# A change to a kernel

A Trainium2 kernel in raw Bass. Each change is traced through the code before it is run; then its result is given, and at the end why.

## The inputs

From the reference program:

~~~python
kernel_name = 'mk_conv_preact_d1_conv_nchw256_r2_e9e849'
_drawn_inputs = setup_inputs
def setup_inputs(seed: int=0):
    np.random.seed(seed)
    _w = jnp.asarray
    def _rec_inputs():
        import jax
        import jax.numpy as jnp
        _gk = jax.random.key(seed)
        x = -8.268e-05 + 0.9999 * jax.random.normal(jax.random.fold_in(_gk, 1), (4, 128, 112, 112), jnp.float32)
        return x
    x = _rec_inputs()
    def _L0_conv_setup():
        import jax, jax.numpy as jnp
        import numpy as np
        WS = 7
        HEADS = 8
        SHIFT = WS // 2
        key = jax.random.key(seed)
        k1, k2, k3 = jax.random.split(key, 3)
        B, C, H, W = (4, 128, 112, 112)
        x = jax.random.normal(k1, (B, C, H, W), dtype=jnp.float32)
        w_qkv = jax.random.normal(k2, (3 * C, C), dtype=jnp.float32) * (1.0 / np.sqrt(C))
        b_qkv = jax.random.normal(k3, (3 * C,), dtype=jnp.float32) * 0.02
        return {'x': x, 'w_qkv': w_qkv, 'b_qkv': b_qkv}
    _L0_conv_all = _L0_conv_setup()
    _L0_conv_in = {k: v for k, v in _L0_conv_all.items() if k in ('w_qkv', 'b_qkv')}
    del _L0_conv_all
    return {'x': x, 'L0_conv_w_qkv': _L0_conv_in['w_qkv'], 'L0_conv_b_qkv': _L0_conv_in['b_qkv']}
def setup_inputs(seed=0):
    import zlib
    import numpy as np
    out = dict(_drawn_inputs(seed))
    spreads = {}
    factors = {}
    for name, (base, spread) in spreads.items():
        noise = np.random.default_rng([zlib.crc32(name.encode()), seed]).standard_normal(out[name].shape)
        drawn = base * np.exp(spread * noise) if base else spread * noise
        out[name] = jnp.asarray(drawn.astype(out[name].dtype))
    for name, factor in factors.items():
        out[name] = (out[name] * factor).astype(out[name].dtype)
    return out
~~~

## The kernel

This version passes the check below. Parts that the changes do not touch are left out, as marked.

~~~python
import numpy as np
import concourse.bass as bass
from concourse import mybir
from contextlib import ExitStack
B, C, H, W = 4, 128, 112, 112
WS, SHIFT, HEADS, GN_GROUPS = 7, 3, 8, 32
HD = C // HEADS
PER = C // GN_GROUPS
EPS = 1e-5
TOK = WS * WS
BANDS = H // WS
NW = W // WS
GW = NW // 2
GT = GW * TOK
HP = HEADS // 2
PC = 2 * HD
QP = TOK + 1
ROWS2 = 2 * QP
PITCH = 64
PAIRS = GW // 2
BAND = WS * W
SLOTS = 2 * BANDS
GROUPS = B * BANDS * 2
STAT = 448
CHUNKS = H * W // STAT
Q_LEN = GW * ROWS2
Q_PAD = 128 - ROWS2
PIECES = 7
NEWTON = 3
X_SCALE, W_SCALE = 2.0, 64.0
R_SCALE = 64.0
def window_attention(nc, x, w_qkv, b_qkv, out):
    f32, f16, bf16, i32 = mybir.dt.float32, mybir.dt.float16, mybir.dt.bfloat16, mybir.dt.int32
    ALU, ACT, AX = mybir.AluOpType, mybir.ActivationFunctionType, mybir.AxisListType
# ... lines 35 to 37 left out
    with ctx:
        def sb(name, shape, dt=f32):
            return ctx.enter_context(nc.sbuf_tensor(name, shape, dt))
        def sem(name):
            return ctx.enter_context(nc.semaphore(name))
# ... lines 43 to 48 left out
        q_masks = sb("q_masks", [C, 2, 2 * Q_LEN + Q_PAD], f16)
        neg_max = sb("neg_max", [ROWS2, 2, HP, GW])
        neg_halves = sb("neg_halves", [ROWS2, HP, 32], bf16)
        neg_rows = sb("neg_rows", [C, ROWS2], bf16)
# ... lines 53 to 85 left out
        exp_scale = sb("exp_scale", [C, 1])
# ... lines 87 to 90 left out
        g_sum, g_var, rs, rs_t = (sb(n, [C, 8]) for n in ("g_sum", "g_var", "rs", "rs_t"))
        half_bits = sb("half_bits", [C, 8], i32)
        agg = sb("agg", [C, 2])
        mean_c, rstd_c = sb("mean_c", [C, 32]), sb("rstd_c", [C, 32])
        shift_c = sb("shift_c", [C, 1])
        psum = ctx.enter_context(nc.psum_tensor("psum", [128, 8, 512], f32))
        ROW_BANKS, COL_BANKS, OUT_BANKS = slice(0, 2), slice(2, 4), slice(6, 8)
        NEG_BANK, SUM_BANK, QK_BANK, V_BANK, INV_BANK = 0, 3, 4, 5, 5
        PLACE = [w // 2 + PAIRS * (w % 2) for w in range(GW)]
        SPARE_SUM = slice(PAIRS * ROWS2, PAIRS * ROWS2 + TOK)
        SPARE = slice(PAIRS * ROWS2, (PAIRS + 1) * ROWS2)
        loaded0 = [sem(f"loaded_first_{n}") for n in range(PIECES)]
        loaded = [None] + [sem(f"loaded_image_{b}") for b in range(1, B)]
        w_loaded, stored = sem("w_loaded"), sem("stored")
        consts, sized, fitted = sem("consts"), sem("sized"), sem("fitted")
        line_loaded, line_ready = sem("line_loaded"), sem("line_ready")
# ... lines 107 to 109 left out
        stats_done, norm_ready = sem("stats_done"), sem("norm_ready")
        waited, waited_sp, waited_pe = sem("waited"), sem("waited_sp"), sem("waited_pe")
        xn_ready, x_high, x_split = sem("xn_ready"), sem("x_high"), sem("x_split")
        k_mm, q_mm, v_mm = sem("k_mm"), sem("q_mm"), sem("v_mm")
        k_evac, k_high, k_split = sem("k_evac"), sem("k_high"), sem("k_split")
        q_high, q_low, q_masked = sem("q_high"), sem("q_low"), sem("q_masked")
        row_mm = [sem("row_mm_0"), sem("row_mm_1")]
        max_done = [sem("max_done_0"), sem("max_done_1")]
        neg_high, neg_split, neg_mm, neg_ready = (sem(n) for n in ("neg_high", "neg_split", "neg_mm", "neg_ready"))
        col_mm = [sem("col_mm_0"), sem("col_mm_1")]
        exp_done = [sem("exp_done_0"), sem("exp_done_1")]
        v_evac, sum_mm, out_mm = sem("v_evac"), sem("sum_mm"), sem("out_mm")
        inv_done, inv_high, inv_split, inv_mm = (sem(n) for n in ("inv_done", "inv_high", "inv_split", "inv_mm"))
        even_done, join_done, mixed_done, add_done = (sem(n) for n in ("even_done", "join_done", "mixed_done", "add_done"))
        def wait(engine, semaphore, count):
            if not isinstance(count, int) or count > 0:
                engine.wait_ge(semaphore, count)
        def in_windows(flat, first, n):
            rows = flat.rearrange("p (r c) -> p r c", c=W)[:, :, first:first + n * WS]
            return rows.rearrange("p r (w c) -> p w r c", c=WS)
        def pieces(half):
            if half == 0:
                return [(0, GW, 0, WS, SHIFT)]
            first = SHIFT + GW * WS
            return [(0, GW - 1, 0, WS, first), (GW - 1, 1, 0, WS - SHIFT, W - (WS - SHIFT)), (GW - 1, 1, WS - SHIFT, SHIFT, 0)]
        def token_view(tokens, piece):
            w0, n, c0, nc_, _ = piece
            return tokens[:, w0:w0 + n, :].rearrange("p w (r c) -> p w r c", c=WS)[:, :, :, c0:c0 + nc_]
        def pixel_view(flat, piece):
            w0, n, c0, nc_, first = piece
            if n > 1:
                return in_windows(flat, first, n)
            rows = flat.rearrange("p (r c) -> p r c", c=W)[:, :, first:first + nc_]
            return rows.rearrange("p r (w c) -> p w r c", c=nc_)
        block = ctx.enter_context(nc.Block())
        @block.sync
        def _(sp):
            sp.dma_start(w_nat[:, :, :], w_qkv.rearrange("(j o) c -> o j c", j=3)).then_inc(w_loaded, 16)
            sp.dma_start(bias[:, :], b_qkv.rearrange("(j o) -> o j", j=3), allow_slow_non_contiguous=True).then_inc(w_loaded, 16)
            def load_rows(b, row, n, semaphore, slot_row):
                sp.dma_start(image[:, slot_row * W:(slot_row + n) * W],
                             x_v[b, :, row * W:(row + n) * W]).then_inc(semaphore, 16)
# ... lines 152 to 160 left out
            def store_band(b, y):
                t = b * BANDS + y
                sp.wait_ge(add_done, 2 * t + 2)
                sp.sem_inc(waited_sp, 1)
                at = (y & 1) * BAND
                top = (WS - SHIFT) * W
                src = stage[:, bass.ds(at, BAND)]
                sp.dma_start(out_v[bass.ds(b, 1), :, bass.ds((y * WS + SHIFT) * W, top)].rearrange("b c n -> c (b n)"),
                             src[:, 0:top]).then_inc(stored, 16)
                sp.dma_start(out_v[bass.ds(b, 1), :, bass.ds(((y + 1) & (BANDS - 1)) * BAND, BAND - top)]
                             .rearrange("b c n -> c (b n)"), src[:, top:BAND]).then_inc(stored, 16)
            def load_band(b_static, y):
                at = (b_static % 2) * BANDS * BAND + y * BAND
                top = (WS - SHIFT) * W
                slot = image[:, bass.ds(at, BAND)]
                sp.dma_start(slot[:, 0:top], x_v[b_static, :, bass.ds((y * WS + SHIFT) * W, top)]).then_inc(loaded[b_static], 16)
                sp.dma_start(slot[:, top:BAND], x_v[b_static, :, bass.ds(((y + 1) & (BANDS - 1)) * BAND, BAND - top)]
                             ).then_inc(loaded[b_static], 16)
            def wait_stored(b, y):
                sp.wait_ge(stored, 32 * (b * BANDS + y) + 32)
                sp.sem_inc(waited_sp, 1)
# ... lines 182 to 187 left out
            with sp.Fori(2, B) as b:
                with sp.Fori(0, BANDS) as y:
                    store_band(b, y)
                    wait_stored(b, y)
        def live(g):
            return not isinstance(g, int) or 0 <= g < GROUPS
        @block.gpsimd
        def _(pool):
            nc.gpsimd.memset(ident[:, :], 0.0).then_inc(pool_chain, 1)
            pool.wait_ge(pool_chain, 1)
            nc.gpsimd.affine_select(out=ident[:, :], in_=ident[:, :], compare_op=ALU.not_equal, fill=1.0, base=0,
                                    pattern=[[-1, C]], channel_multiplier=1).then_inc(ident_made, 1)
            pool.wait_ge(sized, 1)
            nc.gpsimd.partition_all_reduce(size_all[:, :], size[:, :], C, bass.bass_isa.ReduceOp.max).then_inc(sized, 1)
            nc.gpsimd.memset(same_head[:, :, :], 0.0).then_inc(consts, 1)
            pool.wait_ge(consts, 1)
            for c in range(HP):
                for e in range(2):
                    at = c * PC + e * HD
                    nc.gpsimd.memset(same_head[c * PC:(c + 1) * PC, e, at:at + HD], 1.0).then_inc(consts, 1)
                pool.wait_ge(consts, 2 * c + 3)
            nc.gpsimd.memset(k_hi[:, :, :, TOK:PITCH], 0.0).then_inc(consts, 1)
            nc.gpsimd.memset(k_lo[:, :, :, TOK:PITCH], 0.0).then_inc(consts, 1)
            nc.gpsimd.memset(q_halves[:, :, :, TOK:QP], 0.0).then_inc(consts, 1)
            nc.gpsimd.memset(q_masks[:, :, 2 * Q_LEN:], 0.0).then_inc(consts, 1)
            nc.gpsimd.memset(neg_halves[:, :, :], 0.0).then_inc(consts, 1)
            nc.gpsimd.memset(sum_rows[:, :, :, :, :, :], 0.0).then_inc(consts, 1)
            nc.gpsimd.memset(bias_rows[:, :], 0.0).then_inc(consts, 1)
            nc.gpsimd.memset(ones_rows[:, :, :], 0.0).then_inc(consts, 1)
            pool.wait_ge(consts, 17)
            for a in range(PAIRS):
                for e in range(2):
                    nc.gpsimd.memset(sum_rows[0:TOK, a, e, :, 2 * a, e], 1.0 / R_SCALE).then_inc(consts, 1)
            nc.gpsimd.memset(ones_rows[0:1, :, 0:TOK], 1.0).then_inc(consts, 1)
            pool.wait_ge(consts, 26)
            nc.gpsimd.memset(ones_rows[PC:PC + 1, :, 0:TOK], 1.0).then_inc(consts, 1)
            pool.wait_ge(consts, 27)
            for a in range(PAIRS):
                for e in range(2):
                    nc.gpsimd.memset(sum_rows[PITCH:PITCH + TOK, a, e, :, 2 * a + 1, e], 1.0 / R_SCALE).then_inc(consts, 1)
            pool.wait_ge(consts, 35)
            pool.wait_ge(w_scaled, 6)
            nc.gpsimd.tensor_tensor(w_lo[:, :, :], w_t[:, :, :], w_hi[:, :, :], ALU.subtract).then_inc(w_split, 1)
            def split_x(g, par):
                pool.wait_ge(xn_ready, g + 1)
                wait(pool, v_mm, g - 1)
                pool.sem_inc(waited, 1)
                nc.gpsimd.tensor_scalar(xn_hi[:, par, :, 0:TOK], xn[:, :, :], 1.0, 0.0, ALU.mult, ALU.add).then_inc(x_high, 1)
                pool.wait_ge(x_high, g + 1)
                nc.gpsimd.tensor_tensor(xn_lo[:, par, :, 0:TOK], xn[:, :, :], xn_hi[:, par, :, 0:TOK],
                                        ALU.subtract).then_inc(x_split, 1)
            def split_k(g, par):
                pool.wait_ge(k_evac, g + 1)
                wait(pool, col_mm[1], g - 1)
                pool.sem_inc(waited, 1)
                k = k32[:, :].rearrange("p (w k) -> p w k", k=TOK)
                nc.gpsimd.tensor_scalar(k_hi[:, par, :, 0:TOK], k, 1.0, 0.0, ALU.mult, ALU.add).then_inc(k_high, 1)
                pool.wait_ge(k_high, g + 1)
                nc.gpsimd.tensor_tensor(k_lo[:, par, :, 0:TOK], k, k_hi[:, par, :, 0:TOK], ALU.subtract).then_inc(k_split, 1)
            def split_max(g, par):
                pool.wait_ge(max_done[0], g + 1)
                pool.wait_ge(max_done[1], g + 1)
                wait(pool, neg_mm, g)
                pool.sem_inc(waited, 1)
                nc.gpsimd.tensor_scalar(neg_halves[:, :, 0:GW], neg_max[:, par, :, :], 1.0, 0.0, ALU.mult,
                                        ALU.add).then_inc(neg_high, 1)
                pool.wait_ge(neg_high, g + 1)
                nc.gpsimd.tensor_tensor(neg_halves[:, :, GW:2 * GW], neg_max[:, par, :, :], neg_halves[:, :, 0:GW],
                                        ALU.subtract).then_inc(neg_split, 1)
            def add_image(g, t, half):
                pool.wait_ge(mixed_done, g + 2)
                if half == 0:
                    wait(pool, stored, 32 * (t - 1))
                pool.sem_inc(waited, 1)
                at, st = (t & (SLOTS - 1)) * BAND, (t & 1) * BAND
                for piece in pieces(half):
                    last = nc.gpsimd.tensor_tensor(pixel_view(stage[:, bass.ds(st, BAND)], piece),
                                                   token_view(mixed[:, half, :, :], piece),
                                                   pixel_view(image[:, bass.ds(at, BAND)], piece), ALU.add)
                last.then_inc(add_done, 1)
            def step(g, n, par):
                if live(g - 1):
                    split_max(g - 1, 1 - par)
                if live(g - 3):
                    add_image(g - 3, n - 2 + par, 1 - par)
                if live(g + 2):
                    split_x(g + 2, par)
                if live(g + 1):
                    split_k(g + 1, 1 - par)
            for g in range(-2, 4):
                step(g, g // 2, g & 1)
            with pool.Fori(2, GROUPS // 2 - 1) as n:
                step(2 * n, n, 0)
                step(2 * n + 1, n, 1)
            for g in range(GROUPS - 2, GROUPS + 3):
                step(g, g // 2, g & 1)
        @block.scalar
        def _(act):
            act.wait_ge(ident_made, 1)
            nc.scalar.copy(ident16[:, :], ident[:, 0:ROWS2]).then_inc(copies_made, 1)
            act.wait_ge(picks_found, 1)
            nc.scalar.copy(pick_window[:, :, 0:TOK], window_of[:, :, None].broadcast_to([C, GW, TOK])).then_inc(picks_made, 1)
            act.wait_ge(fitted, 1)
            act.wait_ge(w_transposed, 1)
            for w in (w_hi, w_t):
                for n in range(3):
                    nc.scalar.activation(w[:, n, :], psum[:, QK_BANK, n * C:(n + 1) * C], ACT.Identity,
                                         scale=fit[:, n:n + 1]).then_inc(w_scaled, 1)
            act.wait_ge(picks_found, 2)
            for w in range(GW):
                nc.scalar.activation(pick_head[:, w, :], own_head[:, :], ACT.Identity,
                                     scale=slot_of[:, w:w + 1]).then_inc(picks_made, 1)
            def normalise(g, t, half):
                wait(act, x_split, g)
                at = (t & (SLOTS - 1)) * BAND
                for piece in pieces(half):
                    last = nc.scalar.activation(token_view(xn, piece), pixel_view(image[:, bass.ds(at, BAND)], piece),
                                                ACT.Identity, bias=shift_c[:, 0:1], scale=rstd_c[:, 0:1])
                last.then_inc(xn_ready, 1)
            def evac_k(g):
                act.wait_ge(k_mm, g + 1)
                wait(act, k_split, g)
                nc.scalar.activation(k32[:, :], psum[:, QK_BANK, 0:GT], ACT.Identity, bias=k_bias[:, 0:1]).then_inc(k_evac, 1)
            def evac_q(g):
                act.wait_ge(q_mm, g + 1)
                wait(act, q_masked, g)
                nc.scalar.activation(q_halves[:, 0, :, 0:TOK], psum[:, QK_BANK, 0:GT].rearrange("p (w q) -> p w q", q=TOK),
                                     ACT.Identity, bias=q_bias[:, 0:1]).then_inc(q_high, 1)
            def evac_neg(g):
                act.wait_ge(neg_mm, g + 1)
                wait(act, col_mm[1], g)
                nc.scalar.copy(neg_rows[:, :], psum[:, NEG_BANK, SPARE]).then_inc(neg_ready, 1)
            def exp(g, u):
                act.wait_ge(col_mm[u], g + 1)
                wait(act, out_mm, g)
                nc.scalar.activation(probs_t[:, 2 * u:2 * u + 2, :, :].rearrange("p h a q -> p h (a q)"),
                                     psum[:, COL_BANKS, 0:PAIRS * ROWS2], ACT.Exp, scale=exp_scale[:, 0:1]).then_inc(exp_done[u], 1)
            def evac_v(g, par):
                act.wait_ge(v_mm, g + 1)
                wait(act, out_mm, g - 1)
                nc.scalar.copy(v_rows[:, par, :, :].rearrange("p a d -> p (a d)"), psum[:, V_BANK, :]).then_inc(v_evac, 1)
            def high_inverse(g):
                act.wait_ge(inv_done, g + 1)
                wait(act, inv_split, g)
                nc.scalar.copy(inv_hi[:, :], inv32[:, :]).then_inc(inv_high, 1)
            def evac_even(g):
                act.wait_ge(out_mm, g + 1)
                wait(act, join_done, g + 1)
                even = psum[:, OUT_BANKS, :].rearrange("p s (a q) -> p s a q", a=PAIRS)[:, :, :, 0:TOK]
                nc.scalar.activation(even_out[:, :, :, :], even, ACT.Identity, scale=v_scale[:, 0:1]).then_inc(even_done, 1)
            def step(g, n, par):
                if live(g):
                    evac_q(g)
                if live(g + 2):
                    normalise(g + 2, n + 1, par)
                if live(g - 2):
                    evac_even(g - 2)
                    high_inverse(g - 2)
                if live(g - 1):
                    evac_neg(g - 1)
                if live(g):
                    evac_v(g, par)
                if live(g - 1):
                    exp(g - 1, 0)
                if live(g + 1):
                    evac_k(g + 1)
                if live(g - 1):
                    exp(g - 1, 1)
            act.wait_ge(norm_ready, 1)
            step(-2, -1, 0)
            act.wait_ge(scales_ready, 1)
            for g in range(-1, 4):
                step(g, g // 2, g & 1)
            with act.Fori(2, BANDS - 1) as n:
                step(2 * n, n, 0)
                step(2 * n + 1, n, 1)
            for b in range(1, B):
                act.wait_ge(norm_ready, b + 1)
                with act.Fori(b * BANDS - 1, (b + 1) * BANDS - 1) as n:
                    step(2 * n, n, 0)
# ... lines 368 to 371 left out
        def _(dve):
            chained = [0]
            def chain(instruction):
                chained[0] += 1
                instruction.then_inc(dve_chain, 1)
                dve.wait_ge(dve_chain, chained[0])
# ... lines 378 to 406 left out
            def fit_weights():
                dve.wait_ge(sized, 2)
                chain(nc.vector.tensor_scalar(size_all[:, :], size_all[:, :], 1e-12, 1.0 / W_SCALE, ALU.max, ALU.mult))
                nc.vector.reciprocal(fit[:, :], size_all[:, :]).then_inc(fitted, 1)
            def work_out_scales():
                dve.wait_ge(fitted, 1)
                nc.vector.tensor_scalar(q_bias[:, :], bias[:, 0:1], fit[:, 0:1], X_SCALE, ALU.mult, ALU.mult)
                nc.vector.tensor_scalar(k_bias[:, :], bias[:, 1:2], fit[:, 1:2], X_SCALE, ALU.mult, ALU.mult)
                nc.vector.tensor_scalar(v_scale[:, :], even_odd[:, :], size_all[:, 2:3], 1.0 / (X_SCALE * R_SCALE), ALU.mult, ALU.mult)
                chain(nc.vector.tensor_scalar(low_rows[:, :], low_rows[:, :], -1.0, None, ALU.mult))
                chain(nc.vector.tensor_scalar(exp_scale[:, :], size_all[:, 0:1], size_all[:, 1:2], None, ALU.mult))
                nc.vector.tensor_scalar(exp_scale[:, :], exp_scale[:, :], float(HD) ** -0.5 / X_SCALE ** 2, None,
                                        ALU.mult).then_inc(scales_ready, 1)
                dve.wait_ge(line_loaded, 32)
                dve.wait_ge(consts, 35)
                for row in (slice(0, 1), slice(PC, PC + 1)):
                    chain(nc.vector.tensor_scalar(bias_line[row, :], bias_line[row, :], fit[row, 2:3], X_SCALE, ALU.mult, ALU.mult))
                    last = nc.vector.tensor_copy(bias_rows[row, :], bias_line[row, :])
                chain(last)
                row = slice(PC, PC + 1)
                nc.vector.tensor_tensor(bias_rows[row, :], bias_line[row, :], bias_rows[row, :], ALU.subtract).then_inc(line_ready, 1)
            def take_stats(at, chunk):
                nc.vector.bn_stats(stats[:, bass.ds(chunk, 1), :].rearrange("p o s -> p (o s)"),
                                   image[:, bass.ds(at, STAT)]).then_inc(stats_done, 1)
            linked = [0]
            def link(instruction):
                linked[0] += 1
                instruction.then_inc(agg_chain, 1)
                dve.wait_ge(agg_chain, linked[0])
            def grouped(rows):
                return rows[:, :].rearrange("p (g c) -> p g c", c=PER)
            def gather_channels(b):
                dve.wait_ge(stats_done, CHUNKS * (b + 1))
                link(nc.vector.bn_aggr(agg[:, :], stats[:, :, :].rearrange("p n s -> p (n s)")))
                nc.vector.tensor_copy(mean_blk[:, 0:1], agg[:, 0:1])
                link(nc.vector.tensor_copy(var_blk[:, 0:1], agg[:, 1:2]))
                nc.vector.transpose(mean_row[:, :], mean_blk[:, :])
                link(nc.vector.transpose(var_row[:, :], var_blk[:, :]))
                link(nc.vector.tensor_reduce(g_sum[:, :], grouped(mean_row), AX.X, ALU.add))
            def group_variance():
                link(nc.vector.scalar_tensor_tensor(grouped(work_a), g_sum[:, :, None].broadcast_to([C, 8, PER]), -1.0 / PER,
                                                    grouped(mean_row), ALU.mult, ALU.add))
                link(nc.vector.tensor_tensor(work_b[:, :], work_a[:, :], work_a[:, :], ALU.mult))
                link(nc.vector.tensor_tensor(work_a[:, :], work_b[:, :], var_row[:, :], ALU.add))
                link(nc.vector.tensor_reduce(g_var[:, :], grouped(work_a), AX.X, ALU.add))
                link(nc.vector.tensor_scalar(g_var[:, :], g_var[:, :], 1.0 / PER, EPS, ALU.mult, ALU.add))
            def guess_root():
                link(nc.vector.tensor_scalar(half_bits[:, :], g_var[:, :].bitcast(i32), 1, None, ALU.logical_shift_right))
                link(nc.vector.tensor_scalar(rs[:, :].bitcast(i32), half_bits[:, :], -1.0, float(0x5F3759DF), ALU.mult, ALU.add))
            def refine_root(steps):
                for _ in range(steps):
                    link(nc.vector.tensor_tensor(rs_t[:, :], rs[:, :], rs[:, :], ALU.mult))
                    link(nc.vector.scalar_tensor_tensor(rs_t[:, :], rs_t[:, :], -0.5, g_var[:, :], ALU.mult, ALU.mult))
                    link(nc.vector.scalar_tensor_tensor(rs[:, :], rs_t[:, :], 1.5, rs[:, :], ALU.add, ALU.mult))
            def scatter_groups():
                refine_root(1)
                nc.vector.tensor_scalar(grouped(mean_row), g_sum[:, :, None].broadcast_to([C, 8, PER]), 1.0 / PER, None, ALU.mult)
                link(nc.vector.tensor_scalar(grouped(var_row), rs[:, :, None].broadcast_to([C, 8, PER]), X_SCALE, None, ALU.mult))
                nc.vector.transpose(mean_c[:, :], mean_row[:, :])
                link(nc.vector.transpose(rstd_c[:, :], var_row[:, :]))
            def offer(b):
                wait(dve, xn_ready, b * 2 * BANDS)
                scatter_groups()
                nc.vector.scalar_tensor_tensor(shift_c[:, :], mean_c[:, 0:1], -1.0, rstd_c[:, 0:1], ALU.mult,
                                               ALU.mult).then_inc(norm_ready, 1)
            def low_q(g):
                dve.wait_ge(q_high, g + 1)
                nc.vector.scalar_tensor_tensor(q_halves[:, 1, :, 0:TOK], psum[:, QK_BANK, 0:GT].rearrange("p (w q) -> p w q", q=TOK),
                                               q_bias[:, 0:1], q_halves[:, 0, :, 0:TOK], ALU.add, ALU.subtract).then_inc(q_low, 1)
            def mask_q(g, par):
                dve.wait_ge(q_low, g + 1)
                wait(dve, col_mm[1], g - 1)
                both = q_masks[:, par, 0:2 * Q_LEN].rearrange("p (n e q) -> p n e q", e=2, q=QP)
                for e in range(2):
                    last = nc.vector.tensor_scalar(both[:, :, e, :], q_halves[:, :, :, :].rearrange("p l w q -> p (l w) q"),
                                                   even_odd[:, e:e + 1], None, ALU.mult)
                last.then_inc(q_masked, 1)
            def maximum(g, par, j):
                dve.wait_ge(row_mm[j], g + 1)
                wait(dve, neg_split, g - 1)
                nc.vector.tensor_reduce(neg_max[:, par, 2 * j:2 * j + 2, :], psum[0:ROWS2, ROW_BANKS, 0:GT]
                                        .rearrange("p h (w k) -> p h w k", k=TOK), AX.X, ALU.max, negate=True).then_inc(max_done[j], 1)
            def invert(g):
                dve.wait_ge(sum_mm, g + 1)
                nc.vector.reciprocal(inv32[:, :], psum[:, SUM_BANK, SPARE_SUM]).then_inc(inv_done, 1)
            def low_inverse(g):
                dve.wait_ge(inv_high, g + 1)
                wait(dve, inv_mm, g)
                nc.vector.scalar_tensor_tensor(inv_rows[:, :], inv_hi[:, :], low_rows[:, 0:1], inv32[:, :],
                                               ALU.mult, ALU.add).then_inc(inv_split, 1)
            def join(g):
                dve.wait_ge(even_done, g + 1)
                wait(dve, mixed_done, g + 1)
                odd = psum[:, OUT_BANKS, :].rearrange("p s (a q) -> p (s a) q", a=PAIRS)[:, :, QP:QP + TOK]
                last = nc.vector.scalar_tensor_tensor(summed[:, :, :], odd, v_scale[:, 1:2], even_out[:, :, :, :].rearrange("p s a q -> p (s a) q"),
                                                      ALU.mult, ALU.add)
                last.then_inc(join_done, 1)
            def scale_rows(g, par):
                dve.wait_ge(inv_mm, g + 1)
                dve.wait_ge(join_done, g + 2)
                wait(dve, add_done, g - 1)
                nc.vector.tensor_tensor(mixed[:, par, :, :].rearrange("p (a s) q -> p s a q", s=2),
                                        psum[:, INV_BANK, 0:GT].rearrange("p (s a q) -> p s a q", s=2, q=TOK),
                                        summed[:, :, :].rearrange("p (s a) q -> p s a q", s=2), ALU.mult).then_inc(mixed_done, 1)
            def step(g, n, par, chunks=(), image_at=None, first=None, before=None, after=None):
                if first:
                    first()
                if live(g):
                    low_q(g)
                if live(g - 2):
                    invert(g - 2)
                if live(g):
                    mask_q(g, par)
                if live(g - 2):
                    low_inverse(g - 2)
                    join(g - 2)
                if before:
                    before()
                if live(g):
                    maximum(g, par, 0)
                for chunk in chunks:
                    take_stats(image_at + chunk * STAT, chunk)
                if after:
                    after()
                if live(g - 2):
                    scale_rows(g - 2, par)
                if live(g):
                    maximum(g, par, 1)
            def two_steps(n, chunk=None, image_at=None):
                step(2 * n, n, 0, () if chunk is None else (chunk,), image_at)
                step(2 * n + 1, n, 1, () if chunk is None else (chunk + 1,), image_at)
            def change_image(b):
                n = b * BANDS - 3
                step(2 * n, n, 0, after=lambda: gather_channels(b))
                step(2 * n + 1, n, 1, after=group_variance)
                step(2 * n + 2, n + 1, 0, first=guess_root, after=lambda: refine_root(1))
                step(2 * n + 3, n + 1, 1, first=lambda: refine_root(NEWTON - 2), after=lambda: offer(b))
            for n in range(PIECES):
                if n == PIECES - 2:
                    fit_weights()
                dve.wait_ge(loaded0[n], 16 if n < PIECES - 1 else 32)
                for chunk in range(n * CHUNKS // PIECES, (n + 1) * CHUNKS // PIECES):
                    take_stats(chunk * STAT, chunk)
            gather_channels(0)
            group_variance()
            guess_root()
            refine_root(NEWTON - 1)
            offer(0)
            work_out_scales()
            step(0, 0, 0)
            step(1, 0, 1)
            dve.wait_ge(loaded[1], 32)
            step(2, 1, 0, (0, 1, 2), BANDS * BAND)
            step(3, 1, 1, (3, 4, 5), BANDS * BAND)
            with dve.Fori(2, BANDS - 3) as n:
                two_steps(n, 2 * n + 2, BANDS * BAND)
            for b in (1, 2):
# ... lines 564 to 566 left out
                for n in range(4):
                    dve.wait_ge(loaded[b + 1], 32 * -(-(2 * n + 2) * STAT // BAND))
                    two_steps(first + n, 2 * n, at)
                dve.wait_ge(loaded[b + 1], 32 * BANDS)
# ... lines 571 to 578 left out
        def _(pe):
# ... lines 580 to 585 left out
            pe.wait_ge(w_split, 1)
            pe.wait_ge(consts, 35)
            pe.wait_ge(copies_made, 1)
            pe.wait_ge(picks_made, GW + 1)
            products = ((w_hi, xn_hi), (w_hi, xn_lo), (w_lo, xn_hi))
            def project_k(g, par):
                pe.wait_ge(x_split, g + 1)
                wait(pe, q_low, g)
                for n, (w, xs) in enumerate(products):
                    last = nc.tensor.matmul(psum[:, QK_BANK, 0:GT], w[:, 1, :], xs[:, par, :, 0:TOK], start=n == 0, stop=n == 2)
                last.then_inc(k_mm, 1)
            def project_q(g, par):
                pe.wait_ge(k_evac, g + 1)
                for n, (w, xs) in enumerate(products):
                    last = nc.tensor.matmul(psum[:, QK_BANK, 0:GT], w[:, 0, :], xs[:, par, :, 0:TOK], start=n == 0, stop=n == 2)
                last.then_inc(q_mm, 1)
            def project_v(g, par):
                if isinstance(g, int) and g == 0:
                    pe.wait_ge(line_ready, 1)
                wait(pe, v_evac, g)
                wait(pe, mixed_done, g - 1)
                nc.tensor.matmul(psum[:, V_BANK, :].rearrange("p (a d) -> p a d", a=PAIRS), ones_rows[:, :, :].rearrange("p s k -> p (s k)"),
                                 bias_rows[:, None, :].broadcast_to([C, PAIRS, C]), start=True, stop=False, skip_group_check=True)
                for a in range(PAIRS):
                    for n, (wv, xs) in enumerate(products):
                        last = nc.tensor.matmul(psum[:, V_BANK, a * C:(a + 1) * C],
                                                xs[:, par, 2 * a:2 * a + 2, :].rearrange("p w k -> p (w k)"),
                                                wv[:, 2, :], start=False, stop=n == 2, skip_group_check=True)
                last.then_inc(v_mm, 1)
            def row_scores(g, par, j):
                if j == 0:
                    pe.wait_ge(q_masked, g + 1)
                    pe.wait_ge(k_split, g + 1)
                wait(pe, max_done[1 - j], g + j)
                for w in range(GW):
                    for n, (low, k) in enumerate(((0, k_hi), (0, k_lo), (Q_LEN, k_hi))):
                        for h in (2 * j, 2 * j + 1):
                            rows = slice(h * PC, (h + 1) * PC)
                            last = nc.tensor.matmul(psum[0:ROWS2, ROW_BANKS.start + h - 2 * j, w * TOK:(w + 1) * TOK],
                                                    q_masks[rows, par, low + w * ROWS2:low + (w + 1) * ROWS2], k[rows, par, w, 0:TOK],
                                                    start=n == 0, stop=n == 2, skip_group_check=True)
                last.then_inc(row_mm[j], 1)
            def turn_max(g):
                pe.wait_ge(neg_split, g + 1)
                nc.tensor.matmul(psum[:, NEG_BANK, SPARE], neg_halves[:, :, :].rearrange("p h r -> p (h r)"), ident16[0:ROWS2, :],
                                 start=True, stop=True, skip_group_check=True).then_inc(neg_mm, 1)
            def scores_of_keys(g, par, u, first):
                for a in range(PAIRS):
                    for n, (k, low) in enumerate(((k_hi, 0), (k_lo, 0), (k_hi, Q_LEN))):
                        for s in range(2):
                            w, side = 2 * a + s, slice(PITCH * s, PITCH * (s + 1))
                            for h in (2 * u, 2 * u + 1):
                                rows = slice(h * PC, (h + 1) * PC)
                                last = nc.tensor.matmul(psum[side, COL_BANKS.start + h % 2, a * ROWS2:(a + 1) * ROWS2], k[rows, par, w, :],
                                                        q_masks[rows, par, low + w * ROWS2:low + (w + 1) * ROWS2],
                                                        start=first and a == 0 and n == 0, stop=not first and n == 2, skip_group_check=True)
                return last
            def less_maximum(u, first):
                for a in range(PAIRS):
                    for h in (2 * u, 2 * u + 1):
                        rows = slice(h * PC, (h + 1) * PC)
                        last = nc.tensor.matmul(psum[:, COL_BANKS.start + h % 2, a * ROWS2:(a + 1) * ROWS2],
                                                pick_window[rows, 2 * a:2 * a + 2, :].rearrange("p w k -> p (w k)"),
                                                neg_rows[rows, :], start=first and a == 0, stop=not first, skip_group_check=True)
                return last
            def column_scores(g, par, u):
                if u == 0:
                    wait(pe, exp_done[1], g)
                    wait(pe, inv_done, g)
                    scores_of_keys(g, par, u, True)
                    pe.wait_ge(neg_ready, g + 1)
                    last = less_maximum(u, False)
                else:
                    pe.wait_ge(exp_done[0], g + 1)
                    less_maximum(u, True)
                    last = scores_of_keys(g, par, u, False)
                last.then_inc(col_mm[u], 1)
            def sum_keys(g):
                pe.wait_ge(exp_done[0], g + 1)
                pe.wait_ge(exp_done[1], g + 1)
                for a in range(PAIRS):
                    for e in range(2):
                        for c in range(HP):
                            last = nc.tensor.matmul(psum[c * PC:(c + 1) * PC, SUM_BANK, SPARE_SUM],
                                                    sum_rows[:, a, e, :, :, :].rearrange("p t w s -> p (t w s)"),
                                                    probs_t[:, c, a, e * QP:e * QP + TOK],
                                                    start=a + e == 0, stop=a + e == PAIRS, skip_group_check=True)
                last.then_inc(sum_mm, 1)
            def weigh(g, par):
                pe.wait_ge(v_evac, g + 1)
                wait(pe, join_done, g + 1)
                pe.sem_inc(waited_pe, 1)
                for a in range(PAIRS):
                    for c in range(HP):
                        for s in range(2):
                            side = slice(PITCH * s, PITCH * (s + 1))
                            last = nc.tensor.matmul(psum[c * PC:(c + 1) * PC, OUT_BANKS.start + s, a * C:a * C + ROWS2],
                                                    v_rows[side, par, a, c * PC:(c + 1) * PC], probs_t[side, c, a, :],
                                                    start=True, stop=True, skip_group_check=True)
                last.then_inc(out_mm, 1)
            def spread_inverse(g, after_v=True):
                pe.wait_ge(inv_split, g + 1)
                if after_v:
                    pe.wait_ge(v_evac, g + 3)
                else:
                    pe.wait_ge(mixed_done, g + 1)
                for w in range(GW):
                    last = nc.tensor.matmul(psum[:, INV_BANK, PLACE[w] * TOK:(PLACE[w] + 1) * TOK], pick_head[:, w, :], inv_rows[:, :],
                                            start=True, stop=True, skip_group_check=True)
                last.then_inc(inv_mm, 1)
            def step(g, par):
                if live(g - 2):
                    sum_keys(g - 2)
                    weigh(g - 2, par)
                if live(g):
                    project_v(g, par)
                if live(g - 1):
                    turn_max(g - 1)
                    column_scores(g - 1, 1 - par, 0)
                if live(g):
                    row_scores(g, par, 0)
                if live(g - 2):
                    spread_inverse(g - 2, live(g))
                if live(g + 1):
                    project_k(g + 1, 1 - par)
                if live(g - 1):
                    column_scores(g - 1, 1 - par, 1)
                if live(g):
                    row_scores(g, par, 1)
                if live(g + 1):
                    project_q(g + 1, 1 - par)
            for g in range(-1, 2):
                step(g, g & 1)
            with pe.Fori(1, GROUPS // 2 - 1) as n:
                step(2 * n, 0)
                step(2 * n + 1, 1)
            for g in range(GROUPS - 2, GROUPS + 2):
                step(g, g & 1)
_INS = ["x", "L0_conv_w_qkv", "L0_conv_b_qkv"]
_OUT = (B, C, H, W)
def kernel(**inputs):
# ... lines 727 to 731 left out
    for name in _INS:
        a = _np.ascontiguousarray(inputs[name])
        arrays[f"in_{name}_dram"] = a
        args.append(nc.dram_tensor(f"in_{name}_dram", a.shape, mybir.dt.from_np(a.dtype), kind="ExternalInput").ap())
    args.append(nc.dram_tensor("out_dram", _OUT, mybir.dt.float32, kind="ExternalOutput").ap())
# ... lines 737 to 740 left out
~~~

## The check

Each version is built for the chip and then run in the instruction-level simulator with its race detector on. The run must end, and the outputs must be finite and agree with the reference within bounds. A version can fail by a data race, a semaphore race, a deadlock, NaN or inf, wrong values, a read of memory that it has not written, or a refusal by the build. The simulator fills memory that was never written with NaN and refuses most reads of bytes that still belong to an earlier tile.

## Change 1, to the kernel above

~~~diff
--- before.py
+++ after.py
@@ -94,7 +94,7 @@
         mean_c, rstd_c = sb("mean_c", [C, 32]), sb("rstd_c", [C, 32])
         shift_c = sb("shift_c", [C, 1])
         psum = ctx.enter_context(nc.psum_tensor("psum", [128, 8, 512], f32))
-        ROW_BANKS, COL_BANKS, OUT_BANKS = slice(0, 2), slice(2, 4), slice(6, 8)
+        ROW_BANKS, COL_BANKS, OUT_BANKS = slice(0, 2), (slice(6, 8), slice(2, 4)), slice(6, 8)
         NEG_BANK, SUM_BANK, QK_BANK, V_BANK, INV_BANK = 0, 3, 4, 5, 5
         PLACE = [w // 2 + PAIRS * (w % 2) for w in range(GW)]
         SPARE_SUM = slice(PAIRS * ROWS2, PAIRS * ROWS2 + TOK)
@@ -116,7 +116,7 @@
         row_mm = [sem("row_mm_0"), sem("row_mm_1")]
         max_done = [sem("max_done_0"), sem("max_done_1")]
         neg_high, neg_split, neg_mm, neg_ready = (sem(n) for n in ("neg_high", "neg_split", "neg_mm", "neg_ready"))
-        col_mm = [sem("col_mm_0"), sem("col_mm_1")]
+        col_mm = sem("col_mm")
         exp_done = [sem("exp_done_0"), sem("exp_done_1")]
         v_evac, sum_mm, out_mm = sem("v_evac"), sem("sum_mm"), sem("out_mm")
         inv_done, inv_high, inv_split, inv_mm = (sem(n) for n in ("inv_done", "inv_high", "inv_split", "inv_mm"))
@@ -238,7 +238,7 @@
                                         ALU.subtract).then_inc(x_split, 1)
             def split_k(g, par):
                 pool.wait_ge(k_evac, g + 1)
-                wait(pool, col_mm[1], g - 1)
+                wait(pool, col_mm, g - 1)
                 pool.sem_inc(waited, 1)
                 k = k32[:, :].rearrange("p (w k) -> p w k", k=TOK)
                 nc.gpsimd.tensor_scalar(k_hi[:, par, :, 0:TOK], k, 1.0, 0.0, ALU.mult, ALU.add).then_inc(k_high, 1)
@@ -268,12 +268,12 @@
             def step(g, n, par):
                 if live(g - 1):
                     split_max(g - 1, 1 - par)
+                if live(g):
+                    split_k(g, par)
                 if live(g - 3):
                     add_image(g - 3, n - 2 + par, 1 - par)
                 if live(g + 2):
                     split_x(g + 2, par)
-                if live(g + 1):
-                    split_k(g + 1, 1 - par)
             for g in range(-2, 4):
                 step(g, g // 2, g & 1)
             with pool.Fori(2, GROUPS // 2 - 1) as n:
@@ -315,13 +315,13 @@
                                      ACT.Identity, bias=q_bias[:, 0:1]).then_inc(q_high, 1)
             def evac_neg(g):
                 act.wait_ge(neg_mm, g + 1)
-                wait(act, col_mm[1], g)
+                wait(act, col_mm, g)
                 nc.scalar.copy(neg_rows[:, :], psum[:, NEG_BANK, SPARE]).then_inc(neg_ready, 1)
             def exp(g, u):
-                act.wait_ge(col_mm[u], g + 1)
+                act.wait_ge(col_mm, g + 1)
                 wait(act, out_mm, g)
                 nc.scalar.activation(probs_t[:, 2 * u:2 * u + 2, :, :].rearrange("p h a q -> p h (a q)"),
-                                     psum[:, COL_BANKS, 0:PAIRS * ROWS2], ACT.Exp, scale=exp_scale[:, 0:1]).then_inc(exp_done[u], 1)
+                                     psum[:, COL_BANKS[u], 0:PAIRS * ROWS2], ACT.Exp, scale=exp_scale[:, 0:1]).then_inc(exp_done[u], 1)
             def evac_v(g, par):
                 act.wait_ge(v_mm, g + 1)
                 wait(act, out_mm, g - 1)
@@ -337,21 +337,20 @@
                 nc.scalar.activation(even_out[:, :, :, :], even, ACT.Identity, scale=v_scale[:, 0:1]).then_inc(even_done, 1)
             def step(g, n, par):
                 if live(g):
-                    evac_q(g)
+                    evac_k(g)
+                if live(g - 1):
+                    evac_neg(g - 1)
                 if live(g + 2):
                     normalise(g + 2, n + 1, par)
                 if live(g - 2):
+                    high_inverse(g - 2)
                     evac_even(g - 2)
-                    high_inverse(g - 2)
-                if live(g - 1):
-                    evac_neg(g - 1)
                 if live(g):
                     evac_v(g, par)
+                if live(g + 1):
+                    evac_q(g + 1)
                 if live(g - 1):
                     exp(g - 1, 0)
-                if live(g + 1):
-                    evac_k(g + 1)
-                if live(g - 1):
                     exp(g - 1, 1)
             act.wait_ge(norm_ready, 1)
             step(-2, -1, 0)
@@ -475,7 +474,7 @@
                                                q_bias[:, 0:1], q_halves[:, 0, :, 0:TOK], ALU.add, ALU.subtract).then_inc(q_low, 1)
             def mask_q(g, par):
                 dve.wait_ge(q_low, g + 1)
-                wait(dve, col_mm[1], g - 1)
+                wait(dve, col_mm, g - 1)
                 both = q_masks[:, par, 0:2 * Q_LEN].rearrange("p (n e q) -> p n e q", e=2, q=QP)
                 for e in range(2):
                     last = nc.vector.tensor_scalar(both[:, :, e, :], q_halves[:, :, :, :].rearrange("p l w q -> p (l w) q"),
@@ -512,11 +511,11 @@
                 if first:
                     first()
                 if live(g):
-                    low_q(g)
+                    mask_q(g, par)
                 if live(g - 2):
                     invert(g - 2)
-                if live(g):
-                    mask_q(g, par)
+                for chunk in chunks:
+                    take_stats(image_at + chunk * STAT, chunk)
                 if live(g - 2):
                     low_inverse(g - 2)
                     join(g - 2)
@@ -524,12 +523,12 @@
                     before()
                 if live(g):
                     maximum(g, par, 0)
-                for chunk in chunks:
-                    take_stats(image_at + chunk * STAT, chunk)
+                if live(g - 2):
+                    scale_rows(g - 2, par)
+                if live(g + 1):
+                    low_q(g + 1)
                 if after:
                     after()
-                if live(g - 2):
-                    scale_rows(g - 2, par)
                 if live(g):
                     maximum(g, par, 1)
             def two_steps(n, chunk=None, image_at=None):
@@ -553,6 +552,7 @@
             refine_root(NEWTON - 1)
             offer(0)
             work_out_scales()
+            step(-1, -1, 1)
             step(0, 0, 0)
             step(1, 0, 1)
             dve.wait_ge(loaded[1], 32)
@@ -589,13 +589,13 @@
             pe.wait_ge(picks_made, GW + 1)
             products = ((w_hi, xn_hi), (w_hi, xn_lo), (w_lo, xn_hi))
             def project_k(g, par):
-                pe.wait_ge(x_split, g + 1)
-                wait(pe, q_low, g)
+                pe.wait_ge(q_low, g + 1)
                 for n, (w, xs) in enumerate(products):
                     last = nc.tensor.matmul(psum[:, QK_BANK, 0:GT], w[:, 1, :], xs[:, par, :, 0:TOK], start=n == 0, stop=n == 2)
                 last.then_inc(k_mm, 1)
             def project_q(g, par):
-                pe.wait_ge(k_evac, g + 1)
+                pe.wait_ge(x_split, g + 1)
+                wait(pe, k_evac, g)
                 for n, (w, xs) in enumerate(products):
                     last = nc.tensor.matmul(psum[:, QK_BANK, 0:GT], w[:, 0, :], xs[:, par, :, 0:TOK], start=n == 0, stop=n == 2)
                 last.then_inc(q_mm, 1)
@@ -621,45 +621,35 @@
                     for n, (low, k) in enumerate(((0, k_hi), (0, k_lo), (Q_LEN, k_hi))):
                         for h in (2 * j, 2 * j + 1):
                             rows = slice(h * PC, (h + 1) * PC)
-                            last = nc.tensor.matmul(psum[0:ROWS2, ROW_BANKS.start + h - 2 * j, w * TOK:(w + 1) * TOK],
-                                                    q_masks[rows, par, low + w * ROWS2:low + (w + 1) * ROWS2], k[rows, par, w, 0:TOK],
+                            last = nc.tensor.matmul(psum[:, ROW_BANKS.start + h - 2 * j, w * TOK:(w + 1) * TOK],
+                                                    q_masks[rows, par, low + w * ROWS2:low + w * ROWS2 + 128], k[rows, par, w, 0:TOK],
                                                     start=n == 0, stop=n == 2, skip_group_check=True)
                 last.then_inc(row_mm[j], 1)
             def turn_max(g):
                 pe.wait_ge(neg_split, g + 1)
                 nc.tensor.matmul(psum[:, NEG_BANK, SPARE], neg_halves[:, :, :].rearrange("p h r -> p (h r)"), ident16[0:ROWS2, :],
                                  start=True, stop=True, skip_group_check=True).then_inc(neg_mm, 1)
-            def scores_of_keys(g, par, u, first):
+            def column_scores(g, par):
+                wait(pe, exp_done[1], g)
+                wait(pe, inv_done, g)
+                wait(pe, join_done, g + 1)
                 for a in range(PAIRS):
                     for n, (k, low) in enumerate(((k_hi, 0), (k_lo, 0), (k_hi, Q_LEN))):
                         for s in range(2):
                             w, side = 2 * a + s, slice(PITCH * s, PITCH * (s + 1))
-                            for h in (2 * u, 2 * u + 1):
+                            for h in range(HP):
                                 rows = slice(h * PC, (h + 1) * PC)
-                                last = nc.tensor.matmul(psum[side, COL_BANKS.start + h % 2, a * ROWS2:(a + 1) * ROWS2], k[rows, par, w, :],
-                                                        q_masks[rows, par, low + w * ROWS2:low + (w + 1) * ROWS2],
-                                                        start=first and a == 0 and n == 0, stop=not first and n == 2, skip_group_check=True)
-                return last
-            def less_maximum(u, first):
+                                nc.tensor.matmul(psum[side, COL_BANKS[h // 2].start + h % 2, a * ROWS2:(a + 1) * ROWS2], k[rows, par, w, :],
+                                                 q_masks[rows, par, low + w * ROWS2:low + (w + 1) * ROWS2],
+                                                 start=a == 0 and n == 0, stop=False, skip_group_check=True)
+                pe.wait_ge(neg_ready, g + 1)
                 for a in range(PAIRS):
-                    for h in (2 * u, 2 * u + 1):
+                    for h in range(HP):
                         rows = slice(h * PC, (h + 1) * PC)
-                        last = nc.tensor.matmul(psum[:, COL_BANKS.start + h % 2, a * ROWS2:(a + 1) * ROWS2],
+                        last = nc.tensor.matmul(psum[:, COL_BANKS[h // 2].start + h % 2, a * ROWS2:(a + 1) * ROWS2],
                                                 pick_window[rows, 2 * a:2 * a + 2, :].rearrange("p w k -> p (w k)"),
-                                                neg_rows[rows, :], start=first and a == 0, stop=not first, skip_group_check=True)
-                return last
-            def column_scores(g, par, u):
-                if u == 0:
-                    wait(pe, exp_done[1], g)
-                    wait(pe, inv_done, g)
-                    scores_of_keys(g, par, u, True)
-                    pe.wait_ge(neg_ready, g + 1)
-                    last = less_maximum(u, False)
-                else:
-                    pe.wait_ge(exp_done[0], g + 1)
-                    less_maximum(u, True)
-                    last = scores_of_keys(g, par, u, False)
-                last.then_inc(col_mm[u], 1)
+                                                neg_rows[rows, :], start=False, stop=True, skip_group_check=True)
+                last.then_inc(col_mm, 1)
             def sum_keys(g):
                 pe.wait_ge(exp_done[0], g + 1)
                 pe.wait_ge(exp_done[1], g + 1)
@@ -694,26 +684,25 @@
                                             start=True, stop=True, skip_group_check=True)
                 last.then_inc(inv_mm, 1)
             def step(g, par):
+                if live(g):
+                    project_v(g, par)
+                if live(g - 1):
+                    turn_max(g - 1)
                 if live(g - 2):
                     sum_keys(g - 2)
                     weigh(g - 2, par)
-                if live(g):
-                    project_v(g, par)
-                if live(g - 1):
-                    turn_max(g - 1)
-                    column_scores(g - 1, 1 - par, 0)
                 if live(g):
                     row_scores(g, par, 0)
                 if live(g - 2):
                     spread_inverse(g - 2, live(g))
                 if live(g + 1):
-                    project_k(g + 1, 1 - par)
+                    project_q(g + 1, 1 - par)
                 if live(g - 1):
-                    column_scores(g - 1, 1 - par, 1)
+                    column_scores(g - 1, 1 - par)
                 if live(g):
                     row_scores(g, par, 1)
                 if live(g + 1):
-                    project_q(g + 1, 1 - par)
+                    project_k(g + 1, 1 - par)
             for g in range(-1, 2):
                 step(g, g & 1)
             with pe.Fori(1, GROUPS // 2 - 1) as n:
~~~

### Trace

1. The diff, hunk by hunk.
- `COL_BANKS` becomes `(slice(6, 8), slice(2, 4))`: head pairs 0-1 use banks 6-7 (also `OUT_BANKS`), head pairs 2-3 use banks 2-3.
- `col_mm` becomes one semaphore.
- Pool: `split_k(g, par)` moves into step g, after `split_max(g - 1)`.
- ACT: `exp` reads `COL_BANKS[u]`. The step becomes `evac_k(g)`, `evac_neg(g-1)`, `normalise(g+2)`, `high_inverse`, `evac_even`, `evac_v(g)`, `evac_q(g+1)`, two `exp(g-1)`.
- DVE: `low_q(g+1)` moves one step earlier, after `scale_rows`; statistics and hooks move; `step(-1, -1, 1)` is added.
- PE: Q is projected before K. `row_scores` uses 128 stationary columns. `column_scores` is one routine with a new `join_done` wait. The step is reordered.

2. Operands of `row_scores`. `ROWS2` is 100 and `Q_LEN` is 800. The widest slice starts at 800 + 700 = 1500 and ends at 1628, and `q_masks` has 2*800 + 28 = 1628 columns. Who writes 1600:1628? `nc.gpsimd.memset(q_masks[:, :, 2 * Q_LEN:], 0.0)` does, before PE's `consts` wait of 35. Other slices take 28 columns of a following window, written by `mask_q`. Partitions 100-127 of the result are not read, since `maximum` takes `psum[0:ROWS2, ...]`. Bounds hold.

3. The QK bank chain. Group 0: `project_q(0)` waits `x_split` 1, `evac_q(0)` waits `q_mm` 1, `low_q(0)` waits `q_high` 1, `project_k(0)` waits `q_low` 1, and `evac_k(0)` waits `k_mm` 1. Then `project_q(1)` waits `k_evac` 1. Group 60 repeats this with 61. The added `step(-1, -1, 1)` supplies `low_q(0)`. For `k32`, `evac_k(g)` waits `k_split` g. For `q_halves`, `evac_q(g+1)` waits `q_masked` g+1. The chain closes at each link.

4. `xn_hi` reuse: `split_x(g+2)` waits `v_mm` g+1, so `project_v(g)` has completed. Both projections of g are earlier on PE, and the Trainium skill's page "TensorE: Matmul & The Clock Gate" says matmuls complete in program order. `k_hi` and `q_masks` parity: the writers wait `col_mm` g-1, meaning `column_scores(g-2)` is finished. `row_scores(g-2, 1)` follows that group's own earlier step and precedes it. Closed.

5. Banks 6-7 shared with the output. `weigh(g-2)` writes them, and `evac_even(g-2)` and `join(g-2)` read them. Does `column_scores(g-1)` overwrite too soon? It waits `join_done` (g-1)+1 = g. `scale_rows(g)` waits `join_done` g+2 after `join(g)`, and `weigh(0)` in the passing code waits 1, so the count carries one extra increment; its source is among omitted lines. Count g therefore covers `join(g-2)`. The next `weigh(g-1)` follows `sum_keys`, which waits both `exp_done` counts at g. Closed.

6. Accumulation bits. For each head, a = 0, n = 0 has `start` true on partitions 0-63 and then 64-127; every later column range finds clear bits, overwrites, then adds. The `neg_rows` products add with `start=False`. `sum_keys(g-2)` in bank 3 runs after `exp(g-2, 1)`, and `column_scores(g-1)` waits `inv_done` g-1. Values stay right.

7. V and inverse bank 5. `project_v(g)` waits `mixed_done` g-1, which with the extra increment covers `scale_rows(g-3)`. `spread_inverse(g-2)` waits `v_evac` g+1. The `v_rows` slot is released by `out_mm` g-1. Closed.

8. Bank 0, which holds row scores in columns 0:392 and `SPARE` in columns 400:500 for the turned maximum. Before the change, PE ran `turn_max(g-1)`, then `column_scores(g-1, ..., 0)` with `pe.wait_ge(neg_ready, g + 1)`, then `row_scores(g, par, 0)`. That wait put ACT's read of bank 0 ahead of PE's next writes. Now `column_scores` comes after `row_scores(g, par, 0)`. Does another wait replace it?

9. Take g = 1. After `turn_max(0)`, ACT may run `nc.scalar.copy(neg_rows[:, :], psum[:, NEG_BANK, SPARE])`, raising `neg_ready` to 1. PE goes to `row_scores(1, 1, 0)`, which waits `q_masked` 2, `k_split` 2 and `max_done[1]` 1. `k_split` 2 leads back to `k_evac` 2 from `evac_k(1)`, which stands before `evac_neg(0)` in ACT's step. `q_masked` 2 leads to `evac_q(1)`, in ACT's previous step. `max_done[1]` 1 precedes `turn_max(0)`.

10. A middle trip, g = 60, adds `sum_keys(58)` with `exp_done` 59 and `weigh(58)` with `v_evac` 59: both come from ACT events before `evac_neg(59)`. `project_v(60)` waits `v_evac` 60, from ACT step 59. `join_done` 59 covers join 57. None reaches `neg_ready` 60. The last such pair, g = 127, is the same. So ACT's read of bank 0 and PE's write of bank 0, across all four quadrants, are unordered in every group.

11. Are disjoint columns enough? The Trainium skill's "PSUM — Partial Sum Buffer" says a TensorE write and a ScalarE read in one bank and quadrant collide even at different addresses. By typical durations the short copy probably ends while PE runs the 64 matmuls of `sum_keys` and `weigh`, but at g = 1 those are absent, leaving only the slower `split_k(1)` path. Timing is not an order. DVE's `maximum(g, par, 0)` on bank 0 is likewise unordered with that copy.

12. Deadlock. In DVE step g, `low_q(g+1)` needs `project_q(g+1)`, behind `spread_inverse(g-2)`, which needs `inv_split` and `evac_v(g)`; all precede `low_q` or need only earlier DVE work. `column_scores(g-1)` waits join g-2, earlier in the same DVE step. `offer(b)` in step 32b-3 waits `xn_ready` 32b, from `normalise(32b-1)` in that ACT step. No cycle appears. DVE's last loop is left out; a dynamic trip at g = 127 would wait for `q_high` 129, but this stays undecided.

13. `col_mm` is raised only by PE, once per group, with `wait_ge` readers, so it gives no semaphore race.

14. Weighing: values, bounds and printed waits hold, apart from bank 0, where the ordering wait between `evac_neg(g-1)` and `row_scores(g, par, 0)` is gone. It is met first at g = 1. The forecast is a PSUM bank conflict; the doubt is whether disjoint columns that rarely coincide in time are reported. The unseen DVE tail is a smaller risk.

Verdict before the run: it fails with a data race (chance of passing: 30 in 100).

### Result

The version failed with a data race.

~~~text
PsumBankConflict: PSUM bank conflict (core 0): PE WRITE(psum) and the earlier Activation READ(psum) both use PSUM bank 0, partitions 0-31, and nothing orders them: the earlier instruction is Activation instruction #27 and engine PE is only synchronized with Activation instructions through #26.
Prior Instruction I-661 : ACT TensorCopy wait:S[neg_mm]>=1 out=[dt.bfloat16@neg_rows_set:[[100, 128], [1, 100]]] in=[dt.float32@psum_set+400:[[4096, 128], [1, 100]]]  update:S[neg_ready]++1
Current Instruction I-2879 :  PE Matmult wait:S[max_done_1]>=1 out=[dt.float32@psum_set:[[4096, 128], [1, 49]]] in=[dt.float16@k_hi_set+512:[[1024, 32], [1, 49]], dt.float16@q_masks_set+1628:[[3256, 32], [1, 128]]] start_tensor_calc=True stop_tensor_calc=False tile_size=(32, 128) tile_position=(0, 0) 
~~~

## Trying a fix

Steps 8 to 10 found this. ACT #27, the copy from psum+400 raising `neg_ready`, is `evac_neg(0)`; the PE write waiting `max_done_1` is `row_scores(1, 1, 0)`, parity shown by offsets 512 and 1628. PE must wait `neg_ready` g before that write, beside its other `j == 0` waits.

~~~diff
--- before.py
+++ after.py
@@ -617,4 +617,5 @@
                     pe.wait_ge(q_masked, g + 1)
                     pe.wait_ge(k_split, g + 1)
+                    wait(pe, neg_ready, g)
                 wait(pe, max_done[1 - j], g + j)
                 for w in range(GW):
~~~

Count g is reached by `evac_neg(g-1)`, whose needs are `turn_max(g-1)`, `column_scores(g-2)` and `evac_k(g)`, all supplied before `row_scores(g, par, 0)`, so no cycle arises. `maximum(g, par, 0)` follows through `row_mm[0]`. No bank or column changes. The remaining doubt is the left-out DVE tail: a dynamic trip at g = 127 would wait for `q_high` 129 and hang. That weighs as a moderate risk. Chance of passing: 77 in 100.

The patched version passed the check.

The pass confirms that the added wait orders the copy before the scores; the patched version was not run on a chip. It cures the fault and gives up only the overlap of the copy with `row_scores(g, par, 0)`. The try's "PE must wait `neg_ready` g" is too strong: with `evac_neg(g-1)` moved before `evac_k(g)`, `k_split` g+1 would likely carry that order, untested. The forecast's doubt about the DVE tail guessed at left-out lines, and no hang appeared.

## Why change 1 failed

Bank and quadrant decide, not address. The Trainium skill's PSUM page says that a TensorE write overlapping a ScalarE read there raises `PSUM_COLLISION` and can corrupt the read, so a chip is exposed whenever the two overlap; how often they would is not run. Before the change, the `neg_ready` wait inside `column_scores(g - 1, 1 - par, 0)` stood ahead of `row_scores(g, par, 0)` and protected it.

The trace in hindsight. The forecast was right. Steps 8 to 10 decided it, with the right pair and the first group, g = 1.

Step 11 is false in part: "DVE's `maximum(g, par, 0)` on bank 0 is likewise unordered with that copy". From g = 2 on, DVE first runs `low_inverse(g-2)` and `join(g-2)`, which wait for `inv_high` and `even_done` at g-1, and ACT issues both after `evac_neg(g-1)`. Only at g = 1 is that work absent.

Steps 5, 7 and 12 leaned on left-out lines for the extra `join_done` and `mixed_done` increments and DVE's last loop. The patched version passes with these unchanged, so in the simulator they neither hang nor fail. The failing run also answers step 14's doubt: disjoint columns are reported.

To carry over. When a PE routine is moved behind another, list the waits it carried for the routines after it, and check PSUM by bank and quadrant, since a read of spare columns still needs an order against another engine's writes to other columns in the same bank and quadrant.
